# A change to a kernel

A Trainium2 kernel in raw Bass for eight cores. Each change is traced through the code before it is run; then its result is given, and at the end why.

## The inputs

From the reference program:

~~~python
kernel_name = 'mk_macaron_d1_jaxref_4096_70c49c'
~~~

The reference program's inputs, by name, type and shape, before any split over the cores:

~~~text
L0_attn_x: float32 [2, 4096, 4096]
L0_attn_Wq: float32 [4096, 4096]
L0_attn_Wk: float32 [128, 4096]
L0_attn_Wv: float32 [128, 4096]
L0_attn_Wo: float32 [4096, 4096]
L0_ffn_W_base: float32 [4096, 4096]
L0_ffn_b_base: float32 [4096]
L0_ffn_W_router: float32 [8, 4096]
L0_ffn_A: float32 [8, 16, 4096]
L0_ffn_B: float32 [8, 4096, 16]
~~~

## The kernel

This version passes the check below. Parts that the changes do not touch are left out, as marked.

~~~python
import numpy as np
import concourse.bass as bass
import concourse.mybir as mybir
from concourse.bass_utils import run_bass_kernel_spmd
from contextlib import ExitStack
F32 = mybir.dt.float32
BF16 = mybir.dt.bfloat16
AX = mybir.AxisListType
ALU = mybir.AluOpType
ACT = mybir.ActivationFunctionType
D = 4096
NC = 32
H = 32
DH = 128
OWN = 1024
EXT = 1536
NKC = EXT // 128
SCALE = 1.0 / float(np.sqrt(128.0))
EPS = 1e-5
AW = 56784
def resh(ap, shape):
    names = [chr(97 + i) for i in range(len(shape))]
    return ap.rearrange("p (" + " ".join(names) + ") -> p " + " ".join(names),
                        **{n: s for n, s in zip(names, shape)})
class Region:
    def __init__(self, t, off, words):
        self.t, self.off, self.end = t, off, off + words
    def f32(self, words, shape=None):
        o = self.off
        self.off += words
        assert self.off <= self.end, (self.off, self.end)
        ap = self.t[:, o:o + words]
        return resh(ap, shape) if shape else ap
    def bf16(self, n, shape=None):
        ap = self.f32((n + 1) // 2).bitcast(BF16)
        return resh(ap, shape) if shape else ap
    def sub(self, words):
        o = self.off
        self.off += words
        assert self.off <= self.end, (self.off, self.end)
        return Region(self.t, o, words)
    def again(self):
        return Region(self.t, self.off, self.end - self.off)
def program(T):
    nc = bass.Bass("TRN2", target_bir_lowering=False, dynamic_dma_scratch_size=2048)
    dt = lambda n, s, d=F32, k="ExternalInput": nc.dram_tensor(n, s, d, kind=k).ap()
    xp_h = dt("xp", [12, 128, D])
# ... lines 48 to 54 left out
    wr_h = dt("wr", [128, NC * 8])
    bs_h = dt("bs", [128, D])
    bb_h = dt("bb", [128, NC])
    cos_h = dt("cosx", [3, 128, 512])
    sin_h = dt("sinx", [3, 128, 512])
    a01_h = dt("a01", [128, 16])
    vm_h = dt("vm", [128, NKC])
    eye_h = dt("eye", [128, 128])
# ... lines 63 to 66 left out
    E = ctx.enter_context
    arena = E(nc.sbuf_tensor("arena", [128, AW], F32))
    PS = E(nc.psum_tensor("PS", [128, 4096], F32))
# ... lines 70 to 73 left out
    cst = root.sub(1488)
    XCR = [root.sub(8192) for _ in range(3)]
    OR = root.sub(16384)
    WR = [root.sub(2048) for _ in range(3)]
    SGR = root.sub(4096)
    KVR = root.sub(4096)
    xc = [r.again().bf16(NC * 512, (NC, 512)) for r in XCR]
    wring = [r.bf16(NC * 128, (NC, 128)) for r in WR]
    stg_r = SGR.again()
    stg = [stg_r.f32(2048) for _ in range(2)]
# ... lines 84 to 89 left out
    bh = cst.f32(NC)
    vmf = cst.f32(NKC)
    vmb = cst.bf16(NKC)
    a01 = cst.f32(16)
    eyef = cst.f32(128)
    rst = cst.f32(NC * 8)
# ... lines 96 to 116 left out
    f1 = dict(ar=f_ar, acc1=o1.f32(1536), acc2=o1.f32(1536))
# ... lines 118 to 131 left out
    OT = OR.again().bf16(2 * H * 512, (2, H, 512))
# ... lines 133 to 137 left out
    f2.update(acc1=kv2.f32(1024), acc2=kv2.f32(1024), sqs=[kv2.f32(512) for _ in range(2)],
              rh=kv2.f32(1024))
    FF = {"f1": f1, "wo": f2, "f2": f2}
    kvr = KVR.again()
    krb = kvr.bf16(EXT)
    vext = kvr.bf16(NKC * 130, (NKC, 130))
    tab = [[kvr.f32(512) for _ in range(2)] for _ in range(2)]
    tab = {0: tab[0], 1: tab[1], 2: tabh}
    att = XCR[2].again()
    sgb = [att.bf16(3072) for _ in range(2)]
    rt1 = [att.f32(512) for _ in range(2)]
    rt2 = [att.f32(512) for _ in range(2)]
    qrb = [att.bf16(512) for _ in range(2)]
    utm = [att.f32(128) for _ in range(4)]
    obf = [att.bf16(128) for _ in range(8)]
    usm = [att.f32(8) for _ in range(2)]
    x2v = XCR[2].again().f32(8192)
    xbuf = [KVR.again().f32(4096), x2v[:, 0:4096], x2v[:, 4096:8192], SGR.again().f32(4096)]
    up0 = XCR[0].again().f32(8192)
    x2s = [up0[:, 4096 + k * 1024:4096 + (k + 1) * 1024] for k in range(4)]
    x2s += [x2v[:, k * 1024:(k + 1) * 1024] for k in range(8)]
    upo = OR.again().f32(8192)
    x2s += [upo[:, k * 1024:(k + 1) * 1024] for k in range(8)]
    xc3 = [xc[0], xc[2]]
    NAMES = ["cst", "setup", "cast", "rcopy", "pcopy", "hwcopy", "acczero",
             "moments", "sqrt", "normed", "turned", "mturn", "dmul", "hwt", "evac", "acc",
             "mlow", "mrcol", "mhwt", "mk", "mout", "mstat",
             "sq", "meanback", "varback", "ln", "rs1", "tables", "kvhalf", "krope", "vmul", "vdone",
             "mkv", "mvt", "c1v", "c1p", "mq", "rope", "qadd", "msc", "sig", "mav", "comb", "mtr", "ocopy",
             "c2v", "c2p"]
    NAMES += ["stg%d" % k for k in range(2)] + ["xa%d" % k for k in range(4)] + ["xb%d" % k for k in range(4)]
    NAMES += ["xs%d" % k for k in range(4)] + ["st%d" % k for k in range(4)]
    NAMES += ["rg%d" % k for k in range(8)] + ["ry%d" % k for k in range(20)] + ["cs%d" % k for k in range(2)]
    S = {n: E(nc.semaphore("s_" + n)) for n in NAMES}
    C = {n: 0 for n in NAMES}
    def up(name, key, by=1):
        C[name] += by
        T[name, key] = C[name]
        return S[name], by
    def at(name, key):
        return S[name], T.get((name, key), 1)
    TK, TV, TQ, TO, TF = 32, 33, 34, 66, 98
    halves = [(0, 0), (0, 1), (1, 0), (1, 1), ("wa", 0), ("wa", 1), (2, 0), (2, 1), ("bs", 0), ("bs", 1)]
    halves += [(k, hf) for k in range(3, TO + 7) for hf in range(2)] + [("wa2", 0), ("wa2", 1)]
    halves += [(TO + 7, 0), (TO + 7, 1), ("bs2", 0), ("bs2", 1)]
    halves += [(k, hf) for k in range(TO + 8, TF + 32) for hf in range(2)]
    HALF = {key: m for m, key in enumerate(halves)}
    def half_src(key):
        k, hf = key
        cols = slice(hf * 2048, (hf + 1) * 2048)
        if k in ("wa", "wa2"):
            return wa_h[:, cols]
        if k in ("bs", "bs2"):
            return bs_h[:, cols]
        if k < TK:
            return wb_h[k][:, cols]
        if k == TK:
            return wk_h[:, cols]
        if k == TV:
            return wv_h[:, cols]
        if k < TO:
            return wq_h[k - TQ][:, cols]
        if k < TF:
            return wo_h[k - TO][:, cols]
        return wb_h[k - TF][:, cols]
    def half_dst(key):
        k, hf = key
        ch = slice(hf * 16, (hf + 1) * 16)
        if k == "wa":
            return f1["ar"][:, ch, 0:128]
        if k == "wa2":
            return f2["ar"][:, ch, 0:128]
        if k == "bs":
            return resh(f1["bb"], (NC, 128))[:, ch, :]
        if k == "bs2":
            return resh(f2["bb"], (NC, 128))[:, ch, :]
        return wring[k % 3][:, ch, :]
# ... lines 215 to 222 left out
    EV = [("f1",) + p for p in order1] + [("wo",) + p for p in ordero] + [("f2",) + p for p in order2]
    EN = {key: n for n, key in enumerate(EV)}
    MM = [("f1",) + p for p in order1] + [("wo",) + p for p in ordero] + [("f2",) + p for p in prods2]
    MN = {key: n for n, key in enumerate(MM)}
    def bank_of(key):
        base = {"f1": 0, "wo": 96, "f2": 96}[key[0]]
        return (MN[key] - base) % 4
    def before_in_bank(key):
        n = MN[key] - 4
        return MM[n] if n >= 0 and (key[0] != "wo" or n >= 96) else None
    tile_last = {}
    for of in range(32):
        tile_last[of] = ("mk", ("f1", of, 2 if of < 29 else 1))
        tile_last[TO + of] = ("mout", ("wo", of, 1))
        tile_last[TF + of] = ("mk", ("f2", of, 1))
    tile_last[TK] = ("mkv", (1, 0))
    tile_last[TV] = ("mkv", (1, 1))
    for h in range(H):
        tile_last[TQ + h] = ("mq", 2 * h + 1)
    xslot = [0, 1, 2, 0, 1, 2, 0, 1, 2, 0, 3, 0]
    x1_seq = [(t, c) for t in (2, 0, 1) for c in range(0, NC, 2)]
    x1_slot = [n % 8 if n < 32 else n % 4 for n in range(48)]
    x1_after, nx = [], 8
    for n in range(48):
        x1_after.append([])
        while nx < 48 and nx - (8 if nx < 36 else 4) <= n:
            x1_after[n].append(nx)
            nx += 1
    x1_of = {}
    for n, (t, c) in enumerate(x1_seq):
        x1_of[(t, c)] = x1_of[(t, c + 1)] = n
    c1 = lambda n: "c1p" if n % 4 == 3 else "c1v"
    MB = {2: (6, 4), 0: (7, 5), 1: (6, 4)}
    x2_seq = [(t, c) for t in range(2) for c in range(0, NC, 2)]
    x2_slot = [n if n < 12 else 12 + (n - 12) % 8 for n in range(32)]
    x2_after, nx = [], 20
    for n in range(32):
# ... lines 260 to 268 left out
    NU = 2 * H
    SC_AT = [13, 15, 18, 23, 26, 29]
    SB = [(2,), (3,), (4,), (5,), (0, 1), (6, 7)]
    AV_AT = {0: 0, 4: 1, 16: 2, 21: 3}
    kv_bank = {2: (0, 1), 0: (2, 3), 1: (4, 5)}
    def ext_slot(e):
        return 8 + e if e < 2 else (e - 2 if e < 10 else e)
    def s_col(j, p):
        if 2 <= j <= 5:
            return (j - 2) * 512 + p * 128
        if j < 2:
            return 2048 + j * 256 + p * 128
        return 2560 + (j - 6) * 256 + (p - 2) * 128
    def sc_bank(u, k):
        return 2 + (6 * u + k) % 3
    def sync(sy):
        sy.dma_start(out=eyef, in_=eye_h).then_inc(*up("cst", 0, 16))
        sy.dma_start(out=bh, in_=bb_h).then_inc(*up("cst", 1, 16))
        sy.dma_start(out=vmf, in_=vm_h).then_inc(*up("cst", 2, 16))
        sy.dma_start(out=a01, in_=a01_h).then_inc(*up("cst", 3, 16))
        sy.dma_start(out=rst, in_=wr_h).then_inc(*up("cst", 4, 16))
        def half(*key):
            m = HALF[key]
            if m >= 2:
                sy.wait_ge(*at("cast", m - 2))
            if m in (10, 11):
                sy.wait_ge(*at("normed", 10))
            sy.dma_start(out=stg[m % 2], in_=half_src(key)).then_inc(*up("stg%d" % (m % 2), m, 16))
        def tile(k):
            half(k, 0)
            half(k, 1)
        def piece(i):
            k = xslot[i]
            if i == 10:
                sy.wait_ge(*at("cast", HALF[("bs", 1)]))
            earlier = [j for j in range(i) if xslot[j] == k]
            if earlier:
                sy.wait_ge(*at("normed", earlier[-1]))
            sy.dma_start(out=xbuf[k][:, 0:2048], in_=xp_h[i][:, 0:2048]).then_inc(*up("xa%d" % k, i, 16))
            sy.dma_start(out=xbuf[k][:, 2048:4096], in_=xp_h[i][:, 2048:4096]).then_inc(*up("xb%d" % k, i, 16))
        def residual(n):
            if n >= len(EV):
                return
            stage, of, t = EV[n]
            k = n % 4
            if stage == "wo" and n - 96 < 4:
                sy.wait_ge(*at("mq", NU - 1))
            elif n >= 4:
                sy.wait_ge(*at("st%d" % k, n - 4))
                before, before_of, _ = EV[n - 4]
                if before != "f2":
                    sy.wait_ge(*at("sq", n - 4))
                    if before_of < 29:
                        sy.wait_ge(*at("acc", ("a1", n - 4)))
            if stage == "f2":
                m = EN["wo", of, t]
                sy.wait_ge(*at("st%d" % (m % 4), m))
            src = {"f1": xr_h, "wo": x1h, "f2": x2h}[stage]
            sy.dma_start(out=FF[stage]["xs"][k], in_=src[t, of]).then_inc(*up("xs%d" % k, n, 16))
        def x1_load(n):
# ... lines 329 to 331 left out
            if earlier:
                sy.wait_ge(*at(c1(earlier[-1]), earlier[-1]))
            for of in (c, c + 1):
                m = EN["f1", of, t]
                sy.wait_ge(*at("st%d" % (m % 4), m))
            if n < 8:
                sy.wait_ge(*at("hwcopy", ("f1", 2)))
                sy.wait_ge(*at("mturn", (10, 3)))
                sy.wait_ge(*at("normed", 11))
            sy.dma_start(out=resh(ring4[k], (2, 512)), in_=x1h[t, c:c + 2].rearrange("c p n -> p c n")
                         ).then_inc(*up("rg%d" % k, n, 16))
        def x1_loads_behind(first, count):
            for n in range(first, first + count):
                for m in x1_after[n]:
                    x1_load(m)
        for i in range(4):
            piece(i)
        tile(0)
        tile(1)
        half("wa", 0)
        half("wa", 1)
        tile(2)
        for i in range(4, 8):
            piece(i)
        half("bs", 0)
        half("bs", 1)
        for n in range(4):
            residual(n)
        for i in range(8, 12):
            piece(i)
            if i > 8:
                residual(i - 5)
        for n in range(7, 10):
            residual(n)
        tile(3)
        for n in range(10, 13):
            residual(n)
        tile(4)
        tile(5)
        n = 13
        for of in range(3, 29):
            if of + 3 < 32:
                tile(of + 3)
            for t in range(3):
                residual(n)
                n += 1
                if of == 25:
                    for m in ((0, 1, 2, 3), (4, 5), (6, 7))[t]:
                        x1_load(m)
        def residual1(n):
            if n < 96:
                residual(n)
        tile(TK)
        residual1(91)
# ... lines 386 to 398 left out
        x1_loads_behind(26, 3)
        def table(t, j, earlier):
            sy.wait_ge(*at("mk", ("f1", 31, 1)))
            if earlier is not None:
                sy.wait_ge(*at("tables", (earlier, 1)))
            sy.dma_start(out=csr[2 * j], in_=cos_h[t]).then_inc(*up("cs%d" % j, (t, 0), 16))
            sy.dma_start(out=csr[2 * j + 1], in_=sin_h[t]).then_inc(*up("cs%d" % j, (t, 1), 16))
# ... lines 406 to 438 left out
        def x2_loads_behind(first, count):
            for n in range(first, first + count):
                for m in x2_after[n]:
                    x2_load(m)
        def residualo(n):
            if n < 160:
                residual(n)
        n = 101
        for of in range(1, 29):
# ... lines 448 to 489 left out
        for n in range(164, 167):
            residual(n)
        tile(TF + 5)
        for n in range(167, 171):
            residual(n)
        n = 171
        for of in range(3, 32):
            if of > 3 and of + 3 < 32:
                tile(TF + of + 3)
            for t in range(2):
                if (of, t) != (3, 0):
                    residual(n)
                    n += 1
            if of == 3:
                tile(TF + 6)
    def gpsimd(q):
        q.wait_ge(*at("acczero", "f1"))
        q.drain()
        last_sum = {}
        def store(stage, of, t, sums=True):
            n = EN[stage, of, t]
            f = FF[stage]
            xs = f["xs"][n % 4]
            dst = {"f1": x1h, "wo": x2h, "f2": out_h}[stage]
            q.wait_ge(*at("evac", n))
            q.dma_start(out=dst[t, of], in_=xs).then_inc(*up("st%d" % (n % 4), n, 16))
            if sums:
                a1 = f["acc1"][:, tk(t)]
                a2 = f["acc2"][:, tk(t)]
                if (stage, t) in last_sum:
                    q.wait_ge(*at("acc", ("a2", last_sum[stage, t])))
                q.tensor_tensor(a1, a1, xs, ALU.add).then_inc(*up("acc", ("a1", n)))
                q.wait_ge(*at("sq", n))
                q.tensor_tensor(a2, a2, f["sqs"][n % 2], ALU.add).then_inc(*up("acc", ("a2", n)))
                last_sum[stage, t] = n
# ... lines 525 to 527 left out
        for of in range(3, 29):
            for t in range(3):
                store("f1", of, t)
        def center1(first, count):
            for n in range(first, first + count):
                if n % 4 == 3:
                    t, c = x1_seq[n]
                    q.wait_ge(*at("rg%d" % x1_slot[n], n))
                    q.wait_ge(*at("meanback", ("f1", t)))
                    q.wait_ge(*at("mk", ("f1", 31, t)))
                    q.tensor_tensor(xc[t][:, c:c + 2, :], resh(ring4[x1_slot[n]], (2, 512)),
                                    f1["acc1"][:, tk(t)].unsqueeze(1).broadcast_to([128, 2, 512]),
                                    ALU.subtract).then_inc(*up("c1p", n))
# ... lines 541 to 556 left out
        for u in range(NU):
# ... lines 558 to 560 left out
            q.tensor_tensor(qrb[u % 2], rt1[u % 2], rt2[u % 2], ALU.add).then_inc(*up("qadd", u))
        q.wait_ge(*at("acczero", "wo"))
        q.drain()
        store("wo", 0, 0)
        store("wo", 0, 1)
        for of in range(1, 29):
# ... lines 567 to 593 left out
        for of, t in order2:
# ... lines 595 to 597 left out
    def scalar(a):
        def cast(*key, parts=1, behind=None):
            m = HALF[key]
            k, hf = key
            if behind is not None:
                a.wait_ge(*behind)
            a.wait_ge(*at("stg%d" % (m % 2), m))
            if not isinstance(k, str) and k >= 3 and hf == 0:
                a.wait_ge(*at(*tile_last[k - 3]))
            src, dst = resh(stg[m % 2], (16, 128)), half_dst(key)
            n = 16 // parts
            for j in range(parts - 1):
                a.activation(dst[:, j * n:(j + 1) * n, :], src[:, j * n:(j + 1) * n, :], ACT.Copy)
            a.activation(dst[:, 16 - n:16, :], src[:, 16 - n:16, :], ACT.Copy).then_inc(*up("cast", m))
        def tile(k, parts=1):
            cast(k, 0, parts=parts)
            cast(k, 1, parts=parts)
        def deviation(i):
            a.wait_ge(*at("moments", i))
            a.activation(std[i % 2], meanvar[i % 2][:, 1:2], ACT.Sqrt, bias=eps4, scale=4.0).then_inc(*up("sqrt", i))
        def turned(i):
            t, p = i // 4, i % 4
            for g in range(4):
                a.wait_ge(*at("mturn", (i, g)))
                a.activation(xc[t][:, 8 * g:8 * g + 8, p * 128:(p + 1) * 128],
                             resh(bankh(6 + g % 2)[:, 0:1024], (8, 128)), ACT.Copy).then_inc(*up("turned", (i, g)))
        def gate(stage, t):
            if stage == "f2":
                a.wait_ge(*at("mrcol", t))
                if t > 0:
                    a.wait_ge(*at("hwt", (stage, t - 1)))
                a.activation(rcol, bank(6)[:, 0:4], ACT.Copy).then_inc(*up("rcopy", t))
            a.wait_ge(*at("dmul", (stage, t)))
            a.activation(p1, dm, ACT.Sigmoid, scale=2.0)
            a.activation(p2, dm, ACT.Sigmoid, scale=-2.0).then_inc(*up("pcopy", (stage, t)))
        def hwcopy(stage, t):
            a.wait_ge(*at("mhwt", (stage, t)))
            a.activation(FF[stage]["hw"][:, tk(t)], bankh(4)[:, 0:512], ACT.Copy).then_inc(*up("hwcopy", (stage, t)))
        def sq(stage, of, t):
            n = EN[stage, of, t]
            f = FF[stage]
            a.wait_ge(*at("evac", n))
            if stage == "wo" and n - 96 < 2:
                a.wait_ge(*at("acczero", "wo"))
            elif n >= 2:
                a.wait_ge(*at("acc", ("a2", n - 2)))
            a.activation(f["sqs"][n % 2], f["xs"][n % 4], ACT.Square).then_inc(*up("sq", n))
        def late(stage, of, t):
            n = EN[stage, of, t]
            f = FF[stage]
            s = f["sqs"][n % 2].bitcast(BF16)
            a.wait_ge(*at("evac", n))
            ps, po, pt = EV[n - 2]
            if po < 29:
                a.wait_ge(*at("acc", ("a2", n - 2)))
            else:
                a.wait_ge(*at("mstat", (ps, pt, po - 29)))
            a.activation(s[:, 0:512], f["xs"][n % 4], ACT.Copy)
            a.activation(s[:, 512:1024], f["xs"][n % 4], ACT.Square).then_inc(*up("sq", n))
        def stat(stage, t, mb):
            f = FF[stage]
            a.wait_ge(*at("mstat", (stage, t, 2)))
            a.activation(f["acc1"][:, tk(t)], bank(mb), ACT.Copy)
            a.activation(f["acc2"][:, tk(t)], bank(mb), ACT.Square).then_inc(*up("meanback", (stage, t)))
        for i in range(3):
            deviation(i)
            turned(i)
        cast(0, 0)
        deviation(3)
        turned(3)
        cast(0, 1)
        tile(1)
        a.wait_ge(*at("cst", 4))
        a.activation(f1["ar"][:, :, 128:136], resh(rst, (NC, 8)), ACT.Copy)
        cast("wa", 0)
        cast("wa", 1)
        tile(2)
        gate("f1", 0)
        hwcopy("f1", 0)
        for i in range(4, 8):
            deviation(i)
            turned(i)
        cast("bs", 0)
        cast("bs", 1)
        for of in range(3):
            sq("f1", of, 0)
        deviation(8)
        gate("f1", 1)
        hwcopy("f1", 1)
        for of in range(3):
            deviation(9 + of)
            turned(8 + of)
            sq("f1", of, 1)
        turned(11)
        tile(3)
        gate("f1", 2)
        hwcopy("f1", 2)
        for of in range(3):
            sq("f1", of, 2)
        tile(4)
        for of in range(3, 29):
            tile(of + 2)
            for t in range(3):
# ... lines 701 to 716 left out
        def rs1(t):
            a2 = f1["acc2"][:, tk(t)]
            a.wait_ge(*at("varback", ("f1", t)))
            a.activation(a2, a2, ACT.Ln, bias=eps1, scale=1.0).then_inc(*up("ln", ("f1", t)))
            a.wait_ge(*at("ln", ("f1", t)))
            a.activation(a2, a2, ACT.Exp, scale=-0.5).then_inc(*up("rs1", t))
# ... lines 723 to 727 left out
        def ocopy(u):
            a.wait_ge(*at("mtr", u))
            if u == 0:
                a.wait_ge(*at("vdone", 1))
                for of, t in ((31, 0), (31, 2), (31, 1), (30, 1), (29, 1)):
                    n = EN["f1", of, t]
                    a.wait_ge(*at("st%d" % (n % 4), n))
                a.wait_ge(*at("c1p", 47))
            a.activation(OT[:, u % 2, u // 2, :], bankh(7)[:, 0:512], ACT.Copy).then_inc(*up("ocopy", u))
        def sigmoid(u, k):
            a.wait_ge(*at("msc", (u, k)))
            if u >= 2:
                a.wait_ge(*at("mav", (u - 2, 3)))
            a.activation(sgb[u % 2][:, k * 512:(k + 1) * 512], bank(sc_bank(u, k)), ACT.Sigmoid,
                         scale=SCALE).then_inc(*up("sig", (u, k)))
# ... lines 743 to 755 left out
        for of in range(1, 29):
# ... lines 757 to 781 left out
        def rs2(t):
            rh = f2["rh"][:, tk(t)]
            a.wait_ge(*at("varback", ("wo", t)))
            a.activation(rh, f2["acc2"][:, tk(t)], ACT.Ln, bias=eps4, scale=4.0).then_inc(*up("ln", ("wo", t)))
            a.wait_ge(*at("ln", ("wo", t)))
            a.activation(rh, rh, ACT.Exp, scale=-0.5).then_inc(*up("rs1", ("wo", t)))
# ... lines 788 to 796 left out
        for of in range(3, 30):
# ... lines 798 to 801 left out
    def vector(v):
        v.memset(onesb, 1.0 / D)
        v.memset(onesf, 1.0 / D)
        v.memset(one1, 1.0)
        v.memset(eps1, EPS)
        v.memset(eps4, 4.0 * EPS)
        v.wait_ge(*at("cst", 4))
        v.tensor_copy(idb, eyef).then_inc(*up("setup", 1))
        v.tensor_copy(vmb, vmf)
        v.drain()
        v.tensor_scalar(bh, bh, 0.5, None, ALU.mult)
        v.memset(f1["acc1"], 0.0)
        v.memset(f1["acc2"], 0.0).then_inc(*up("acczero", "f1"))
        def normalise(i):
            j, k = i % 2, xslot[i]
            x = xbuf[k]
            for g in range(8):
                if g == 0:
                    v.wait_ge(*at("xa%d" % k, i))
                if g == 4:
                    v.wait_ge(*at("xb%d" % k, i))
                v.bn_stats(stats[j][:, g, :], x[:, g * 512:(g + 1) * 512])
            v.drain()
            v.bn_aggr(meanvar[j], stats[j]).then_inc(*up("moments", i))
            v.wait_ge(*at("sqrt", i))
            v.reciprocal(rstd[j], std[j])
            v.drain()
            if i >= 2:
                v.wait_ge(*at("mturn", (i - 2, 3)))
            v.tensor_scalar(xnt[j], x, meanvar[j][:, 0:1], rstd[j], ALU.subtract,
                            ALU.mult).then_inc(*up("normed", i))
        arv = resh(PS[:, 4 * 512:6 * 512], (4, 256))
        b8 = lambda x: x.unsqueeze(2).broadcast_to([128, 4, 8])
        def gating(stage, t):
            v.wait_ge(*at("mlow", (stage, t, 3)))
            v.tensor_copy(ltm, arv[:, :, 128:136])
            v.drain()
            v.reduce_max(m1, ltm, axis=AX.X)
            v.drain()
            v.tensor_tensor(eq1, ltm, b8(m1), ALU.is_equal)
            v.drain()
            v.scalar_tensor_tensor(msk, eq1, -1e30, ltm, ALU.mult, ALU.add)
            v.drain()
            v.reduce_max(m2, msk, axis=AX.X)
            v.drain()
            v.tensor_tensor(eq2, msk, b8(m2), ALU.is_equal)
            if stage == "f1":
                v.tensor_tensor(dm, m1, m2, ALU.subtract).then_inc(*up("dmul", (stage, t)))
            else:
                v.tensor_tensor(dm, m1, m2, ALU.subtract)
                v.drain()
                v.wait_ge(*at("rcopy", t))
                v.tensor_tensor(dm, dm, rcol, ALU.mult).then_inc(*up("dmul", (stage, t)))
            v.wait_ge(*at("pcopy", (stage, t)))
            v.scalar_tensor_tensor(eq1, eq1, 2.0, b8(p1), ALU.mult, ALU.mult)
            v.scalar_tensor_tensor(eq2, eq2, 2.0, b8(p2), ALU.mult, ALU.mult)
            v.drain()
            v.tensor_tensor(eq1, eq1, eq2, ALU.add)
            v.drain()
            h4 = resh(hwt, (4, 8, 16))
            if (stage, t) != ("f1", 0):
                v.wait_ge(*at("mhwt", (stage, t - 1) if t > 0 else ("f1", 2)))
            for p in range(3):
                v.tensor_tensor(h4[:, p], resh(arv[:, p, 0:128], (8, 16)),
                                eq1[:, p, :].unsqueeze(2).broadcast_to([128, 8, 16]), ALU.mult)
            v.tensor_tensor(h4[:, 3], resh(arv[:, 3, 0:128], (8, 16)),
                            eq1[:, 3, :].unsqueeze(2).broadcast_to([128, 8, 16]),
                            ALU.mult).then_inc(*up("hwt", (stage, t)))
        def evac(stage, of, t):
            key = (stage, of, t)
            n = EN[key]
            f = FF[stage]
            xs = f["xs"][n % 4]
            b = bank(bank_of(key))
            v.wait_ge(*at("mout", key))
            v.wait_ge(*at("xs%d" % (n % 4), n))
            if stage == "wo":
                v.tensor_tensor(xs, b, xs, ALU.add).then_inc(*up("evac", n))
            elif stage == "f1":
                v.scalar_tensor_tensor(xs, b, bh[:, of:of + 1], xs, ALU.add, ALU.add).then_inc(*up("evac", n))
            else:
                if of == 0:
                    v.wait_ge(*at("rs1", ("wo", t)))
                v.tensor_tensor(b, b, f["rh"][:, tk(t)], ALU.mult)
                v.drain()
                v.scalar_tensor_tensor(xs, b, bh[:, of:of + 1], xs, ALU.add, ALU.add).then_inc(*up("evac", n))
        def varback(stage, t, sb):
            a2 = FF[stage]["acc2"][:, tk(t)]
            v.wait_ge(*at("meanback", (stage, t)))
            v.tensor_tensor(a2, bank(sb), a2, ALU.subtract).then_inc(*up("varback", (stage, t)))
        for i in range(4):
            normalise(i)
        gating("f1", 0)
        for i in range(4, 8):
            normalise(i)
        for of in range(3):
            evac("f1", of, 0)
        normalise(8)
        gating("f1", 1)
        for of in range(3):
            normalise(9 + of)
            evac("f1", of, 1)
        gating("f1", 2)
        for of in range(3):
            evac("f1", of, 2)
        for of in range(3, 29):
            for t in range(3):
                evac("f1", of, t)
        def center1(first, count):
            for n in range(first, first + count):
                if n % 4 != 3:
                    t, c = x1_seq[n]
                    v.wait_ge(*at("rg%d" % x1_slot[n], n))
                    if n % 16 == 0:
                        v.wait_ge(*at("meanback", ("f1", t)))
                        v.wait_ge(*at("mk", ("f1", 31, t)))
                    v.tensor_tensor(xc[t][:, c:c + 2, :], resh(ring4[x1_slot[n]], (2, 512)),
                                    bank(MB[t][0]).unsqueeze(1).broadcast_to([128, 2, 512]),
                                    ALU.subtract).then_inc(*up("c1v", n))
# ... lines 921 to 937 left out
        def tables(t, j):
            a2 = f1["acc2"][:, tk(t)]
            v.wait_ge(*at("cs%d" % j, (t, 1)))
            v.wait_ge(*at("rs1", t))
            v.tensor_tensor(tab[t][0], csr[2 * j], a2, ALU.mult)
            v.tensor_tensor(tab[t][1], csr[2 * j + 1], a2, ALU.mult).then_inc(*up("tables", (t, 1)))
            v.drain()
        def rotate(src, tb, r1, r2):
            v.tensor_tensor(r1, src, tb[0], ALU.mult)
            v.tensor_tensor(r2[0:64], src[64:128], tb[1][0:64], ALU.mult)
            return v.tensor_tensor(r2[64:128], src[0:64], tb[1][64:128], ALU.mult)
        def keys(t):
            v.wait_ge(*at("mkv", (t, 0)))
            if t == 2:
                v.wait_ge(*at("c1v", 30))
                v.wait_ge(*at("c1p", 31))
            rotate(bank(kv_bank[t][0]), tab[t], f1["tmp"][0], f1["tmp"][1]).then_inc(*up("kvhalf", (t, 0)))
            v.drain()
            v.tensor_tensor(krb[:, tk(t)], f1["tmp"][0], f1["tmp"][1], ALU.add).then_inc(*up("krope", t))
        def values(t):
            j = t % 2
            v.wait_ge(*at("mkv", (t, 1)))
            if t == 2:
                v.wait_ge(*at("mstat", ("f1", 1, 2)))
            if t == 0:
                v.wait_ge(*at("mvt", 2))
            v.tensor_tensor(vTb[j], bank(kv_bank[t][1]), f1["acc2"][:, tk(t)],
                            ALU.mult).then_inc(*up("vmul", t))
        def values_back(t):
            sl = slice(t * 4, t * 4 + 4)
            v.wait_ge(*at("mvt", t))
            v.tensor_tensor(vext[:, sl, 0:128], resh(bankh(7)[:, 0:512], (4, 128)),
                            vmb[:, sl].unsqueeze(2).broadcast_to([128, 4, 128]), ALU.mult)
            v.tensor_copy(vext[:, sl, 128:129], vmb[:, sl].unsqueeze(2)).then_inc(*up("vdone", t))
# ... lines 972 to 991 left out
        def rope(u):
            j = u % 2
            v.wait_ge(*at("mq", u))
            if u >= 2:
                v.wait_ge(*at("qadd", u - 2))
            rotate(bank(j), tab[j], rt1[j], rt2[j]).then_inc(*up("rope", u))
        def combine(u, p):
            U = bank(5 + p % 2)
# ... lines 1000 to 1003 left out
            Q = (u % 2) * 4 + p
# ... lines 1005 to 1029 left out
        v.memset(f2["acc1"], 0.0)
        v.memset(f2["acc2"], 0.0).then_inc(*up("acczero", "wo"))
        for of, t in ordero[:58]:
            evac("wo", of, t)
# ... lines 1034 to 1063 left out
        for of in range(3):
            evac("f2", of, 0)
        gating("f2", 1)
        for of, t in order2[3:]:
            evac("f2", of, t)
    def tensor(t_):
        pe = t_
        def weights(k, c):
            if c == 0:
                pe.wait_ge(*at("cast", HALF[(k, 0)]))
            if c == 16:
                pe.wait_ge(*at("cast", HALF[(k, 1)]))
        def turn(i):
            x = xnt[i % 2]
            if i == 0:
                pe.wait_ge(*at("setup", 1))
            pe.wait_ge(*at("normed", i))
            for g in range(4):
                b = bankh(6 + g % 2)
                if g >= 2:
                    pe.wait_ge(*at("turned", (i, g - 2)))
                elif i > 0:
                    pe.wait_ge(*at("turned", (i - 1, g + 2)))
                for c in range(7):
                    pe.transpose(b[:, c * 128:(c + 1) * 128], x[:, (8 * g + c) * 128:(8 * g + c + 1) * 128], idb)
                pe.transpose(b[:, 896:1024], x[:, (8 * g + 7) * 128:(8 * g + 8) * 128],
                             idb).then_inc(*up("mturn", (i, g)))
        def lowrank(stage, xct, t, p):
# ... lines 1092 to 1095 left out
            if stage == "f1":
                pe.wait_ge(*at("turned", (4 * t + p, 3)))
                if t == 0 and p == 0:
                    pe.wait_ge(*at("cast", HALF[("wa", 1)]))
                if t > 0 and p == 0:
                    pe.wait_ge(*at("hwcopy", ("f1", t - 1)))
                if t > 0 and p == 2:
                    pe.wait_ge(*at("hwt", ("f1", t - 1)))
            else:
                if t == 0 and p == 0:
                    pe.wait_ge(*at("cast", HALF[("bs2", 1)]))
                    pe.wait_ge(*at("varback", ("wo", 0)))
                if t == 0 and p == 2:
                    pe.wait_ge(*at("varback", ("wo", 1)))
                if t == 1 and p == 0:
                    pe.wait_ge(*at("hwcopy", ("f2", 0)))
            for c in range(NC - 1):
                pe.matmul(dst, xct[:, c, cols], ar[:, c, :], start=(c == 0), stop=False)
            pe.matmul(dst, xct[:, 31, cols], ar[:, 31, :], start=False, stop=True).then_inc(*up("mlow", (stage, t, p)))
        def rcolumn(t):
            rh = f2["rh"][:, tk(t)]
            pe.wait_ge(*at("rs1", ("wo", t)))
            if t == 1:
                pe.wait_ge(*at("rcopy", 0))
            for p in range(3):
                pe.matmul(bank(6)[:, p:p + 1], rh[0:1, p * 128:(p + 1) * 128], one1[0:1, 0:1], start=True, stop=True)
            pe.matmul(bank(6)[:, 3:4], rh[0:1, 384:512], one1[0:1, 0:1], start=True,
                      stop=True).then_inc(*up("mrcol", t))
        def gtrans(stage, t):
            pe.wait_ge(*at("hwt", (stage, t)))
            for p in range(3):
                pe.transpose(bankh(4)[:, p * 128:(p + 1) * 128], hwt[:, p * 128:(p + 1) * 128], idb)
            pe.transpose(bankh(4)[:, 384:512], hwt[:, 384:512], idb).then_inc(*up("mhwt", (stage, t)))
        def products(key, xct, k, between=None, stop=False, last=True):
            w = wring[k % 3]
            b = bank(bank_of(key))
            prior = before_in_bank(key)
            if prior is not None:
                pe.wait_ge(*at("evac", EN[prior]))
            for c in range(NC):
                weights(k, c)
                mm = pe.matmul(b, w[:, c, :], xct[:, c, :], start=(c == 0), stop=(stop and c == NC - 1))
                if c == NC - 1:
                    mm.then_inc(*up("mout" if stop else "mk", key))
                if between is not None:
                    between(c)
        def bias(key):
            stage, of, t = key
            f = FF[stage]
            if of < 3:
                pe.wait_ge(*at("hwcopy", (stage, t)))
            pe.matmul(bank(bank_of(key)), f["bb"][:, of * 128:(of + 1) * 128], f["hw"][:, tk(t)], start=False,
                      stop=True).then_inc(*up("mout", key))
        def stat(stage, t, n, mb, sb):
            f = FF[stage]
            if n == 0:
                last = EN[stage, 28, t]
                pe.wait_ge(*at("acc", ("a2", last)))
                pe.matmul(bank(mb), onesf, f["acc1"][:, tk(t)], start=True, stop=False)
                pe.matmul(bank(sb), onesf, f["acc2"][:, tk(t)], start=True, stop=False)
            m = EN[stage, 29 + n, t]
            s = f["sqs"][m % 2].bitcast(BF16)
            pe.wait_ge(*at("sq", m))
            pe.matmul(bank(mb), onesb, s[:, 0:512], start=False, stop=(n == 2))
            pe.matmul(bank(sb), onesb, s[:, 512:1024], start=False,
                      stop=(n == 2)).then_inc(*up("mstat", (stage, t, n)))
        def lowranks(t):
            for p in range(4):
                lowrank("f1", xc[t], t, p)
        for i in range(4):
            turn(i)
        pe.wait_ge(*at("turned", (3, 3)))
        products(("f1", 0, 0), xc[0], 0)
        products(("f1", 1, 0), xc[0], 1)
        lowranks(0)
        products(("f1", 2, 0), xc[0], 2)
        gtrans("f1", 0)
        for i in range(4, 8):
            turn(i)
        lowranks(1)
        pe.wait_ge(*at("cast", HALF[("bs", 1)]))
        for of in range(3):
            bias(("f1", of, 0))
        products(("f1", 0, 1), xc[1], 0)
        gtrans("f1", 1)
        bias(("f1", 0, 1))
        turn(8)
        for of in (1, 2):
            products(("f1", of, 1), xc[1], of)
            bias(("f1", of, 1))
            turn(8 + of)
        turn(11)
        lowranks(2)
        products(("f1", 0, 2), xc[2], 0)
        gtrans("f1", 2)
        bias(("f1", 0, 2))
        for of in (1, 2):
            products(("f1", of, 2), xc[2], of)
            bias(("f1", of, 2))
        for of in range(3, 29):
            for t in range(3):
                products(("f1", of, t), xc[t], of)
                bias(("f1", of, t))
        def stat1(t, n):
            def between(c):
                if c == 18:
                    if n == 0 and t == 2:
                        pe.wait_ge(*at("turned", (11, 3)))
                        pe.wait_ge(*at("hwcopy", ("f1", 2)))
                        pe.wait_ge(*at("hwt", ("f1", 2)))
                    stat("f1", t, n, *MB[t])
            return between
        def stat11(c):
            if c == 18:
                pe.wait_ge(*at("c1v", 14))
                pe.wait_ge(*at("varback", ("f1", 2)))
                stat("f1", 1, 0, *MB[1])
        def group1(of, t, between=None):
            products(("f1", of, t), xc[t], of, between)
            bias(("f1", of, t))
# ... lines 1216 to 1248 left out
        def vtrans(t):
            pe.wait_ge(*at("vmul", t))
            if t == 2:
                pe.wait_ge(*at("c1v", 30))
                pe.wait_ge(*at("c1p", 31))
            if t == 0:
                pe.wait_ge(*at("vdone", 2))
            if t == 1:
                pe.wait_ge(*at("vdone", 0))
            for p in range(3):
                pe.transpose(bankh(7)[:, p * 128:(p + 1) * 128], vTb[t % 2][:, p * 128:(p + 1) * 128], idb)
            pe.transpose(bankh(7)[:, 384:512], vTb[t % 2][:, 384:512], idb).then_inc(*up("mvt", t))
        def stat12(c):
            if c == 10:
                stat("f1", 1, 1, *MB[1])
            if c == 18:
                stat("f1", 1, 2, *MB[1])
# ... lines 1266 to 1270 left out
        def queries(u, between=None):
# ... lines 1272 to 1275 left out
            else:
                pe.wait_ge(*at(*(("kvhalf", (2, 0)) if u == 0 else ("vmul", 2))))
            for c in range(NC):
                if h == 0 and c % 2 == 0:
# ... lines 1280 to 1287 left out
        def score(u, k):
# ... lines 1289 to 1295 left out
            else:
                pe.wait_ge(*at("sig", (u, k - 3) if k >= 3 else (u - 1, k + 3)))
            for i, j in enumerate(js):
                s = ext_slot(4 * (u % 2) + j)
# ... lines 1300 to 1318 left out
        def otrans(u):
            pe.wait_ge(*at("comb", (u, 3)))
            if u > 0:
                pe.wait_ge(*at("ocopy", u - 1))
            for p in range(3):
                pe.transpose(bankh(7)[:, p * 128:(p + 1) * 128], obf[(u % 2) * 4 + p], idb)
            pe.transpose(bankh(7)[:, 384:512], obf[(u % 2) * 4 + 3], idb).then_inc(*up("mtr", u))
        def attend(u):
            def between(c):
                if u >= 1 and c in AV_AT:
                    weigh(u - 1, AV_AT[c])
                if u >= 2 and c == 2:
                    otrans(u - 2)
                if u < NU and c in SC_AT:
                    score(u, SC_AT.index(c))
            return between
# ... lines 1335 to 1341 left out
        def first(t, u, between):
            pe.wait_ge(*at("ocopy", u - 3))
            pe.wait_ge(*at("rope", u - 2 if t == 1 else u - 1))
            w = wring[TO % 3]
            for c in range(31):
                weights(TO, c)
                pe.matmul(bank(t), w[:, c, :], OT[:, t, c, :], start=(c == 0), stop=False)
                between(c)
        def last_head(t):
            pe.wait_ge(*at("ocopy", NU - 2 + t))
            pe.matmul(bank(t), wring[TO % 3][:, 31, :], OT[:, t, 31, :], start=False,
                      stop=True).then_inc(*up("mout", ("wo", 0, t)))
# ... lines 1354 to 1357 left out
        def stat2(t, n):
            def between(c):
                if c == 18:
                    if n == 0 and t == 0:
                        pe.wait_ge(*at("sig", (NU - 1, 5)))
                        pe.wait_ge(*at("comb", (NU - 1, 3)))
                    stat("wo", t, n, *MB2[t])
            return between
        for of in range(1, 29):
# ... lines 1367 to 1378 left out
        def centred(t, between=None):
            def run(c):
                if between is not None:
                    between(c)
                if c % 2 == 1 and c < 31:
                    n = x2_of[(t, c + 1)]
                    pe.wait_ge(*at(c2(n), n))
            pe.wait_ge(*at(c2(16 * t), 16 * t))
            return run
        def group2(of, t, between=None):
            products(("f2", of, t), xc3[t], TF + of, between)
# ... lines 1390 to 1397 left out
        for of in range(3):
# ... lines 1399 to 1407 left out
        for of in range(3):
            bias(("f2", of, 1))
        for of in range(3, 32):
# ... lines 1411 to 1421 left out
def build():
    T = {}
    program(T)[1].close()
    known = dict(T)
    made = program(T)
    assert known == T
    return made
def _rope_tables(pos):
    inv = 1.0 / (10000.0 ** (np.arange(0, DH, 2, dtype=np.float32) / np.float32(DH)))
    f = np.outer(pos.astype(np.float32), inv)
    cos = np.zeros((len(pos), DH), dtype=np.float32)
    sin = np.zeros((len(pos), DH), dtype=np.float32)
    cos[:, 0::2] = np.cos(f); cos[:, 1::2] = np.cos(f)
    sin[:, 0::2] = np.sin(f); sin[:, 1::2] = np.sin(f)
    return cos, sin
def _tiles(w):
    o, i = w.shape
    return np.ascontiguousarray(
        w.reshape(o // 128, 128, i // 128, 128).transpose(0, 3, 2, 1)).reshape(o // 128, 128, i)
def kernel(L0_attn_x, L0_attn_Wq, L0_attn_Wk, L0_attn_Wv, L0_attn_Wo,
           L0_ffn_W_base, L0_ffn_b_base, L0_ffn_W_router, L0_ffn_A, L0_ffn_B):
    x = np.asarray(L0_attn_x, np.float32)
    B, S, _ = x.shape
# ... lines 1445 to 1452 left out
        wa=_tiles(f(L0_ffn_A).reshape(128, D))[0],
        wr=np.ascontiguousarray(wr.reshape(8, NC, 128).transpose(2, 1, 0)).reshape(128, NC * 8),
        bs=np.ascontiguousarray(np.transpose(f(L0_ffn_B), (0, 2, 1)).reshape(128, D)),
# ... lines 1456 to 1504 left out
~~~

## The check

Each version is built for the chip and then run in the instruction-level simulator with its race detector on. The run must end, and the outputs must be finite and agree with the reference within bounds. A version can fail by a data race, a semaphore race, a deadlock, NaN or inf, wrong values, a read of memory that it has not written, or a refusal by the build. The simulator fills memory that was never written with NaN and refuses most reads of bytes that still belong to an earlier tile. The race detector takes semaphore waits and drains, with what follows from them, as order. Queue order serves between TensorE's matmuls and transposes, except in the row-tile case below; on another engine it does not order a compute instruction's write after an earlier compute instruction's read, whatever the distance. It also counts as data races, when nothing orders them, two engines on one PSUM bank and 32-partition quadrant, reads included; two matmuls from different row tiles of one tiling mode into one bank and quadrant; and two Pool instructions in which different Q7 cores both read or both write the same 16 partitions, the cores being counted from each operand's start partition. A wait on an engine's compute instruction covers its earlier compute instructions. Most reads of SBUF or PSUM bytes last written under another tensor's name are refused, padding included.

## Change 1, to the kernel above

~~~diff
--- before.py
+++ after.py
@@ -152,7 +152,9 @@
     obf = [att.bf16(128) for _ in range(8)]
     usm = [att.f32(8) for _ in range(2)]
     x2v = XCR[2].again().f32(8192)
-    xbuf = [KVR.again().f32(4096), x2v[:, 0:4096], x2v[:, 4096:8192], SGR.again().f32(4096)]
+    x1v = XCR[1].again().f32(8192)
+    xbuf = [KVR.again().f32(4096), x2v[:, 0:4096], x2v[:, 4096:8192], SGR.again().f32(4096),
+            x1v[:, 0:4096], x1v[:, 4096:8192]]
     up0 = XCR[0].again().f32(8192)
     x2s = [up0[:, 4096 + k * 1024:4096 + (k + 1) * 1024] for k in range(4)]
     x2s += [x2v[:, k * 1024:(k + 1) * 1024] for k in range(8)]
@@ -165,9 +167,10 @@
              "sq", "meanback", "varback", "ln", "rs1", "tables", "kvhalf", "krope", "vmul", "vdone",
              "mkv", "mvt", "c1v", "c1p", "mq", "rope", "qadd", "msc", "sig", "mav", "comb", "mtr", "ocopy",
              "c2v", "c2p"]
-    NAMES += ["stg%d" % k for k in range(2)] + ["xa%d" % k for k in range(4)] + ["xb%d" % k for k in range(4)]
+    NAMES += ["stg%d" % k for k in range(2)] + ["xa%d" % k for k in range(6)] + ["xb%d" % k for k in range(6)]
     NAMES += ["xs%d" % k for k in range(4)] + ["st%d" % k for k in range(4)]
     NAMES += ["rg%d" % k for k in range(8)] + ["ry%d" % k for k in range(20)] + ["cs%d" % k for k in range(2)]
+    NAMES += ["ya%d" % k for k in range(4)] + ["yb%d" % k for k in range(4)]
     S = {n: E(nc.semaphore("s_" + n)) for n in NAMES}
     C = {n: 0 for n in NAMES}
     def up(name, key, by=1):
@@ -177,7 +180,7 @@
     def at(name, key):
         return S[name], T.get((name, key), 1)
     TK, TV, TQ, TO, TF = 32, 33, 34, 66, 98
-    halves = [(0, 0), (0, 1), (1, 0), (1, 1), ("wa", 0), ("wa", 1), (2, 0), (2, 1), ("bs", 0), ("bs", 1)]
+    halves = [(0, 0), (0, 1), (1, 0), (1, 1), (2, 0), (2, 1), ("wa", 0), ("wa", 1), ("bs", 0), ("bs", 1)]
     halves += [(k, hf) for k in range(3, TO + 7) for hf in range(2)] + [("wa2", 0), ("wa2", 1)]
     halves += [(TO + 7, 0), (TO + 7, 1), ("bs2", 0), ("bs2", 1)]
     halves += [(k, hf) for k in range(TO + 8, TF + 32) for hf in range(2)]
@@ -239,7 +242,7 @@
     tile_last[TV] = ("mkv", (1, 1))
     for h in range(H):
         tile_last[TQ + h] = ("mq", 2 * h + 1)
-    xslot = [0, 1, 2, 0, 1, 2, 0, 1, 2, 0, 3, 0]
+    xslot = [4, 5, 1, 2, 0, 1, 2, 0, 1, 2, 0, 3]
     x1_seq = [(t, c) for t in (2, 0, 1) for c in range(0, NC, 2)]
     x1_slot = [n % 8 if n < 32 else n % 4 for n in range(48)]
     x1_after, nx = [], 8
@@ -282,28 +285,18 @@
     def sc_bank(u, k):
         return 2 + (6 * u + k) % 3
     def sync(sy):
-        sy.dma_start(out=eyef, in_=eye_h).then_inc(*up("cst", 0, 16))
-        sy.dma_start(out=bh, in_=bb_h).then_inc(*up("cst", 1, 16))
-        sy.dma_start(out=vmf, in_=vm_h).then_inc(*up("cst", 2, 16))
-        sy.dma_start(out=a01, in_=a01_h).then_inc(*up("cst", 3, 16))
-        sy.dma_start(out=rst, in_=wr_h).then_inc(*up("cst", 4, 16))
         def half(*key):
             m = HALF[key]
             if m >= 2:
                 sy.wait_ge(*at("cast", m - 2))
             if m in (10, 11):
-                sy.wait_ge(*at("normed", 10))
+                sy.wait_ge(*at("normed", 11))
             sy.dma_start(out=stg[m % 2], in_=half_src(key)).then_inc(*up("stg%d" % (m % 2), m, 16))
         def tile(k):
             half(k, 0)
             half(k, 1)
         def piece(i):
             k = xslot[i]
-            if i == 10:
-                sy.wait_ge(*at("cast", HALF[("bs", 1)]))
-            earlier = [j for j in range(i) if xslot[j] == k]
-            if earlier:
-                sy.wait_ge(*at("normed", earlier[-1]))
             sy.dma_start(out=xbuf[k][:, 0:2048], in_=xp_h[i][:, 0:2048]).then_inc(*up("xa%d" % k, i, 16))
             sy.dma_start(out=xbuf[k][:, 2048:4096], in_=xp_h[i][:, 2048:4096]).then_inc(*up("xb%d" % k, i, 16))
         def residual(n):
@@ -348,23 +341,17 @@
             piece(i)
         tile(0)
         tile(1)
+        tile(2)
         half("wa", 0)
         half("wa", 1)
-        tile(2)
-        for i in range(4, 8):
-            piece(i)
         half("bs", 0)
         half("bs", 1)
         for n in range(4):
             residual(n)
-        for i in range(8, 12):
-            piece(i)
-            if i > 8:
-                residual(i - 5)
-        for n in range(7, 10):
+        for n in range(4, 7):
             residual(n)
         tile(3)
-        for n in range(10, 13):
+        for n in range(7, 13):
             residual(n)
         tile(4)
         tile(5)
@@ -503,8 +490,19 @@
             if of == 3:
                 tile(TF + 6)
     def gpsimd(q):
+        for i in range(4, 12):
+            k = xslot[i]
+            earlier = [j for j in range(i) if xslot[j] == k]
+            if earlier:
+                q.wait_ge(*at("normed", earlier[-1]))
+            if i == 11:
+                q.wait_ge(*at("cast", HALF[("bs", 1)]))
+            q.dma_start(out=xbuf[k][:, 0:2048], in_=xp_h[i][:, 0:2048]).then_inc(*up("ya%d" % k, i, 16))
+            q.dma_start(out=xbuf[k][:, 2048:4096], in_=xp_h[i][:, 2048:4096]).then_inc(*up("yb%d" % k, i, 16))
+            if i == 4:
+                q.memset(f1["acc1"], 0.0)
+                q.memset(f1["acc2"], 0.0).then_inc(*up("acczero", "f1"))
         q.wait_ge(*at("acczero", "f1"))
-        q.drain()
         last_sum = {}
         def store(stage, of, t, sums=True):
             n = EN[stage, of, t]
@@ -659,35 +657,55 @@
             a.wait_ge(*at("mstat", (stage, t, 2)))
             a.activation(f["acc1"][:, tk(t)], bank(mb), ACT.Copy)
             a.activation(f["acc2"][:, tk(t)], bank(mb), ACT.Square).then_inc(*up("meanback", (stage, t)))
-        for i in range(3):
-            deviation(i)
-            turned(i)
+        a.dma_start(out=eyef, in_=eye_h).then_inc(*up("cst", 0, 16))
+        a.dma_start(out=bh, in_=bb_h).then_inc(*up("cst", 1, 16))
+        a.dma_start(out=vmf, in_=vm_h).then_inc(*up("cst", 2, 16))
+        a.dma_start(out=a01, in_=a01_h).then_inc(*up("cst", 3, 16))
+        a.dma_start(out=rst, in_=wr_h).then_inc(*up("cst", 4, 16))
+        deviation(0)
+        turned(0)
+        deviation(1)
+        turned(1)
         cast(0, 0)
+        deviation(2)
+        turned(2)
+        cast(0, 1)
         deviation(3)
+        cast(1, 0)
         turned(3)
-        cast(0, 1)
-        tile(1)
+        cast(1, 1)
+        deviation(4)
+        cast(2, 0)
+        deviation(5)
+        turned(4)
+        cast(2, 1)
         a.wait_ge(*at("cst", 4))
         a.activation(f1["ar"][:, :, 128:136], resh(rst, (NC, 8)), ACT.Copy)
+        deviation(6)
+        turned(5)
         cast("wa", 0)
         cast("wa", 1)
-        tile(2)
-        gate("f1", 0)
-        hwcopy("f1", 0)
-        for i in range(4, 8):
-            deviation(i)
-            turned(i)
+        deviation(7)
+        turned(6)
         cast("bs", 0)
         cast("bs", 1)
+        deviation(8)
+        turned(7)
+        gate("f1", 0)
+        deviation(9)
+        hwcopy("f1", 0)
         for of in range(3):
             sq("f1", of, 0)
-        deviation(8)
         gate("f1", 1)
         hwcopy("f1", 1)
+        deviation(10)
+        a.wait_ge(*at("normed", 9))
+        turned(8)
+        deviation(11)
+        turned(9)
         for of in range(3):
-            deviation(9 + of)
-            turned(8 + of)
             sq("f1", of, 1)
+        turned(10)
         turned(11)
         tile(3)
         gate("f1", 2)
@@ -810,16 +828,14 @@
         v.tensor_copy(vmb, vmf)
         v.drain()
         v.tensor_scalar(bh, bh, 0.5, None, ALU.mult)
-        v.memset(f1["acc1"], 0.0)
-        v.memset(f1["acc2"], 0.0).then_inc(*up("acczero", "f1"))
         def normalise(i):
             j, k = i % 2, xslot[i]
             x = xbuf[k]
             for g in range(8):
                 if g == 0:
-                    v.wait_ge(*at("xa%d" % k, i))
+                    v.wait_ge(*at(("xa%d" if i < 4 else "ya%d") % k, i))
                 if g == 4:
-                    v.wait_ge(*at("xb%d" % k, i))
+                    v.wait_ge(*at(("xb%d" if i < 4 else "yb%d") % k, i))
                 v.bn_stats(stats[j][:, g, :], x[:, g * 512:(g + 1) * 512])
             v.drain()
             v.bn_aggr(meanvar[j], stats[j]).then_inc(*up("moments", i))
@@ -889,17 +905,16 @@
             a2 = FF[stage]["acc2"][:, tk(t)]
             v.wait_ge(*at("meanback", (stage, t)))
             v.tensor_tensor(a2, bank(sb), a2, ALU.subtract).then_inc(*up("varback", (stage, t)))
-        for i in range(4):
+        for i in range(10):
             normalise(i)
-        gating("f1", 0)
-        for i in range(4, 8):
-            normalise(i)
+            if i == 8:
+                gating("f1", 0)
         for of in range(3):
             evac("f1", of, 0)
-        normalise(8)
         gating("f1", 1)
+        normalise(10)
+        normalise(11)
         for of in range(3):
-            normalise(9 + of)
             evac("f1", of, 1)
         gating("f1", 2)
         for of in range(3):
@@ -1166,24 +1181,28 @@
             turn(i)
         pe.wait_ge(*at("turned", (3, 3)))
         products(("f1", 0, 0), xc[0], 0)
+        turn(4)
         products(("f1", 1, 0), xc[0], 1)
+        turn(5)
+        products(("f1", 2, 0), xc[0], 2)
+        turn(6)
         lowranks(0)
-        products(("f1", 2, 0), xc[0], 2)
+        turn(7)
+        pe.wait_ge(*at("turned", (7, 3)))
+        products(("f1", 0, 1), xc[1], 0)
         gtrans("f1", 0)
-        for i in range(4, 8):
-            turn(i)
-        lowranks(1)
         pe.wait_ge(*at("cast", HALF[("bs", 1)]))
         for of in range(3):
             bias(("f1", of, 0))
-        products(("f1", 0, 1), xc[1], 0)
+        lowranks(1)
+        products(("f1", 1, 1), xc[1], 1)
         gtrans("f1", 1)
-        bias(("f1", 0, 1))
         turn(8)
-        for of in (1, 2):
-            products(("f1", of, 1), xc[1], of)
+        products(("f1", 2, 1), xc[1], 2)
+        turn(9)
+        for of in range(3):
             bias(("f1", of, 1))
-            turn(8 + of)
+        turn(10)
         turn(11)
         lowranks(2)
         products(("f1", 0, 2), xc[2], 0)
~~~

### Trace

1. Hunks in order.
   - `xbuf` gains slots 4 and 5, both views of `XCR[1]`.
   - `NAMES` grows to `xa0..5`, `xb0..5`, plus `ya0..3`, `yb0..3`.
   - `halves` puts tile 2 before `wa`.
   - `xslot` becomes [4,5,1,2,0,1,2,0,1,2,0,3].
   - sync loses the constant loads, pieces 4 to 11 and the waits in `piece`; its half 10/11 wait becomes `normed` 11; residuals are regrouped.
   - gpsimd issues pieces 4 to 11, zeroes `f1` acc1/acc2, and loses a drain.
   - scalar issues the constants, and its prologue is reordered.
   - vector loses the two memsets, waits on `ya`/`yb` for i>=4, and reorders normalise, gating and evac.
   - tensor interleaves turns 4 to 11 with the products.

2. Capacity. `x1v` is 8192 f32 words of an 8192-word region, so both 4096-word slots fit and no space is added. The printed names rise by 12 semaphores to just over 100, under the 256 on the core that the Trainium skill's overview gives, of which some are reserved.

3. Does slot 4/5 data collide with `xc[1]`? Pieces 0 and 1 land there with no earlier user shown. `xc[1]` is written by `turned(4..7)`, which waits `mturn`, which follows `normed` 4. Vector reaches `normed` 4 after `normed` 0 and 1, the last reads of slots 4 and 5. Ordered.

4. Slots 1 and 2 lie in `XCR[2]`.
   - Piece 2 uses slot 1, piece 3 slot 2; then 5 and 8 use slot 1, 6 and 9 slot 2.
   - On gpsimd piece 5 waits `normed` 2, piece 6 `normed` 3, piece 8 `normed` 5, piece 9 `normed` 6.
   - `turned(8)` overwrites all chunks of `xc[2]`, so it must follow both the piece 8 and the piece 9 reads. `a.wait_ge(*at("normed", 9))` stands just before it.

5. Slot 0 (`KVR`) takes 4, 7, 10, with waits on `normed` 4 and 7. Slot 3 (`SGR`, the staging) takes piece 11 after `cast` of ("bs",1), m=9. That covers the scalar's earlier read of `stg[0]` for m=8, and both staging DMAs had landed before those casts. Halves 10 and 11 refill staging only after `normed` 11. The moved number 10 to 11 matches piece 11 now being the slot 3 user.

6. DMA counts. `xa4`, `xa5`, `xa1`, `xa2` each get one increment of 16. `ya0` reaches 16, 32, 48 for pieces 4, 7, 10; each next issue waits on the `normed` that already waited for the previous value. So no two piece transfers share a semaphore in flight, the hazard that the Trainium skill's DMA page warns of. `cst` has five transfers, and its printed waits ask for key 4, which is 80: all five landed.

7. `acczero` now has two incrementing engines. gpsimd gives 1 for `f1`, vector later the `wo` one. If the tracing order follows the definitions, the values are 1 and 2; the block registration is not printed. Can the `wo` increment meet gpsimd's wait for 1? Vector reaches it only after first-stage statistics, which wait on gpsimd `acc` sums issued after that wait. So it comes later, and the wait for 2 needs both.

8. The removed `q.drain()`. The first `tensor_tensor` on `a1` reads memset bytes. The memset of acc2 carries the increment, acc1's memset is earlier on Pool, and the wait on `acczero` covers both. The race detector wants a wait or an explicit drain between these dependent Pool instructions; this is one. Memset of f32 SBUF on Pool is legal.

9. Cast order. Scalar casts (0),(1),(2),wa,bs, giving values 1 to 10, equal to the new `halves` positions and to sync's order. `rst` is copied into `ar` before the `wa` casts, and `lowrank` waits for ("wa",1), covering it.

10. Product order. The diff leaves `order1` alone, and the products still run (0,0),(1,0),(2,0),(0,1),(1,1),(2,1),(0,2), so banks are 0,1,2,3,0,1,2. Does (1,1) overrun bank 0? It waits `evac` 0, and bias (0,0), which that needs, is issued earlier on PE. Likewise (2,1) waits `evac` 1. xc[1] is complete by `turned` (7,3) before product (0,1).

11. Banks 4 and 5. `lowranks(0)` writes them; gating 0 reads after `mlow`; `gtrans` follows `hwt`; `lowranks(1)` waits `hwcopy` 0 and, for p=2, `hwt` 0. Round 2 repeats this. Banks 6 and 7 stay under `turned` (i,g-2) and (i-1,g+2), so PE never writes a bank being read.

12. Deadlock run, first part. dev0 to turned3 need only turns 0 to 3 and casts 0 and 1. dev4 needs piece 4, which has no wait. turned4 needs turn 4, after product (0,0) with casts 0. turned5 needs product (1,0), cast already. dev6 needs `moments` 6, after `normed` 5, which needs mturn (3,3). turned6 needs product (2,0), whose casts precede it. dev8 needs `normed` 7, which needs mturn (5,3). turned7 needs turn 7 after `lowranks(0)`; wa is cast by then.

13. Second part. gate 0 needs gating 0, which follows `normed` 8; that needs mturn (6,3), present. dev9 then needs `moments` 9, after gating 0, which gate 0 has fed. PE runs product (0,1), gtrans 0, and hwcopy 0 releases the biases. sq 2 needs the a2 sum of n=0 from gpsimd: its last two pieces need `normed` 7 and the bs cast, both past, so stores run.

14. Third part. gate 1 follows `lowranks(1)`. dev10 precedes turned8, and `moments` 10 does not need mturn 8; `normed` 10 then gets it. dev11 precedes turned9 in the same way. sq of t=1 needs evacs after `normed` 11, which needs mturn (9,3); turn 9 needs only product (2,1). turned10 and turned11 follow. Scalar's tile 3 waits product (0,2), which needs `lowranks(2)` and `evac` 2. No cycle.

15. Sync. Residuals 4 to 6 wait stores and sums 0 to 2, then tile 3 waits `normed` 11, which needs none of the later residuals. Residuals 7 to 12 wait n=3 to 8; sq 6 to 8 come after tile 3, already staged. Progress holds.

16. Vector state. `meanvar`, `stats` and `rstd` alternate by i%2, and the drains in the normalise between separate each reuse; `xnt` waits mturn (i-2,3). `hwt` reuse waits `mhwt` of t-1. The Pool copies [128,2048] are plain loads; the SWDGE scratch limit for them is not checked here.

17. No fault found. The riskiest new access is `turned(8)` overwriting slots 1 and 2, closed by the wait on `normed` 9; next is piece 11 in staging, closed by the bs cast wait and `normed` 11. Left-out region lines leave some doubt. The forecast is a pass.

Verdict before the run: it passes the check (chance of passing: 86 in 100).

### Result

The version passed the check. It also gave the right result on a Trainium2 chip.

## Why change 1 passed

A near version deadlocked:

~~~text
DeadlockException: Deadlock detected!
simulate(): machine quiescent with 5 timeline(s) still parked — deadlock:
  Core 0: DVE waits for ACT, ACT waits for DVE.
  Core 0: DVE is stuck at I-6012 (EventSemaphore, just before kernel.py:872): s_pcopy (Sem104) is 0 and must be >= 1. ACT I-3259 (Activation, kernel.py:630) would add 1, but comes 4 instructions after I-3255, where ACT is stuck; 4 more instructions would add to it.
[cut]
~~~

From that version to this one:

~~~diff
--- before.py
+++ after.py
@@ -692,6 +692,6 @@
         deviation(8)
         turned(7)
+        gate("f1", 0)
         deviation(9)
-        gate("f1", 0)
         hwcopy("f1", 0)
         for of in range(3):
~~~

The place that the near version broke is the two-way exchange between the Vector and Scalar streams around the first gating.

Vector runs `for i in range(10): normalise(i)` with `if i == 8: gating("f1", 0)`, so `moments` 9 is produced only after that gating. `gating` itself stops at `v.wait_ge(*at("pcopy", (stage, t)))`, which the Scalar `gate` must raise. Scalar here issues `gate("f1", 0)` and then `deviation(9)`. The gate needs only `dmul`, which Vector raises before its wait, so `pcopy` reaches 1, Vector goes on to `moments` 9, and `deviation(9)` proceeds.

The near version differs only in that pair, with `deviation(9)` first. Its message has DVE waiting for `s_pcopy`, 0 against 1, and ACT stuck four instructions before the one that would add it. That fits: the `moments` wait, the Sqrt, the `dmul` wait, the first Sigmoid, then the second Sigmoid carrying the increment. ACT's semaphore is not named, but the message says that ACT waits for DVE, and counting four instructions back lands on the wait for `moments` 9.

The deciding rule comes from the code and the message: each engine runs its stream in order, so a wait placed ahead of the increment its producer needs closes a cycle.

The simulator pass settles this build; the chip result was reported separately as right.

The trace in hindsight. Step 13 decided it: "dev9 then needs `moments` 9, after gating 0, which gate 0 has fed" is the order the near version broke. Step 17 nevertheless named `turned(8)` as riskiest.

One wording is false. Step 14 says "turn 9 needs only product (2,1)"; `turn` also waits `normed` 9 and, through its groups, `turned` (8,2), (8,3), (9,0) and (9,1). These are met, since `turned(8)` and `turned(9)` wait on nothing from `normed` 11.

Steps 10, 13 and 15 rest partly on the left-out `order1` and the left-out first stores. The pass settles the doubts of steps 16 and 17 about the Pool loads and the left-out region lines for this build.

To carry over. When prologue work is reordered on two engines that hand values both ways, pair each wait with the increment it needs and check that the increment is not queued behind a wait on the other engine's later work, as with `gate("f1", 0)` and `deviation(9)`.
